# A change to a kernel

A Trainium2 kernel in raw Bass. Each change is traced through the code before it is run; then its result is given, and at the end why.

## The inputs

From the reference program:

~~~python
kernel_name = 'mk_sandwich_d1_jaxref_r8_d37a5f'
~~~

The reference program's inputs, by name, type and shape:

~~~text
L0_attn_x: float32 [1, 2048, 128]
L0_attn_Wq: float32 [128, 128]
L0_attn_bq: float32 [128]
L0_attn_Wk: float32 [128, 128]
L0_attn_bk: float32 [128]
L0_attn_Wv: float32 [128, 128]
L0_attn_bv: float32 [128]
L0_attn_Wo: float32 [128, 128]
L0_attn_bo: float32 [128]
L0_ffn_Wqkv: float32 [6, 128, 3072]
L0_ffn_q_scale: float32 [6, 64]
L0_ffn_k_scale: float32 [6, 64]
L0_ffn_Wo: float32 [6, 1024, 128]
L0_ffn_ln_g: float32 [6, 128]
L0_ffn_ln_b: float32 [6, 128]
L0_ffn_W1: float32 [6, 128, 682]
L0_ffn_b1: float32 [6, 682]
L0_ffn_W2: float32 [6, 341, 128]
L0_ffn_b2: float32 [6, 128]
~~~

## The kernel

This version passes the check below. Parts that the changes do not touch are left out, as marked.

~~~python
from contextlib import ExitStack
import numpy as np
import concourse.bass as bass
from concourse import mybir
F32 = mybir.dt.float32
BF16 = mybir.dt.bfloat16
ALU = mybir.AluOpType
ACT = mybir.ActivationFunctionType
AX = mybir.AxisListType
P = 128
T, C = 2048, 128
NT = T // P
EPS = 1e-5
H1, D1 = 16, 8
HG, NHG = 4, 4
NPAIR = 9
ROWS = NPAIR * D1
QC = 512
NQC = T // QC
SCALE1 = 1.0 / float(np.sqrt(np.float32(D1)))
L, H, DH, W = 6, 16, 64, 32
INNER = H * DH
FF = int(C * 4 * 2 / 3)
WPT = P // W
NTILE = L * NT
PHASES = 4
QK_SCALE = 8.0
NEG = -3.0e38
# ... lines 29 to 52 left out
    before = np.where(a[None, :] < a[:, None], NEG, 0)
# ... lines 54 to 78 left out
CLOSING = {NTILE: (0, 8), NTILE + 1: (8, 14)}
LAST = (14, 16)
LEAD = 70
CLOSE = 26
CHUNKS = ((0, 1), (1, 2), (2, 4))
def items_of(unit):
    pieces = [("max", unit, h, t, c) for t in range(4 * unit, 4 * unit + 4) for h in range(HG) for c in range(1 + (t >= NT // 2))]
    return pieces + [("turn", unit)]
# ... lines 87 to 94 left out
    def busy(engine, start, cost):
        clock[engine] = max(clock[engine], start) + cost
        return clock[engine]
# ... lines 98 to 118 left out
        begin, _, what = min(can, key=lambda c: (max(c[0], clock["pe"] + 8), c[1], c[2]))
# ... lines 120 to 154 left out
    after = [(CLOSE, "yT", 0)]
# ... lines 156 to 159 left out
    for s, what, c in sorted(after, key=lambda i: (i[0], i[1] != "xT", i[2])):
# ... lines 161 to 164 left out
def build(nc, a, out):
    steps, order = schedule()
    NS = len(steps)
    index = {i: n for n, i in enumerate(i for u in range(NQC) for i in items_of(u))}
    NPC = len(index)
    nc.disable_value_cache = True
    with ExitStack() as ctx:
        def sb(name, shape, dt=F32):
            return ctx.enter_context(nc.sbuf_tensor(name, shape, dt))
        def sem(name):
            return ctx.enter_context(nc.semaphore(name))
        bank = ctx.enter_context(nc.psum_tensor("bank", [P, 8, 512], F32))
        qk_parts = nc.dram_tensor("qk_parts", (2, 3, P, T), BF16, kind="Internal").ap()
        max_parts = nc.dram_tensor("max_parts", (NHG * NQC, 3, HG * 4, P), BF16, kind="Internal").ap()
# ... lines 179 to 203 left out
        arena = sb("arena", [P, 30976])
        used = [0]
        def part(*shape, dt=F32):
            size = int(np.prod(shape)) // (2 if dt == BF16 else 1)
            v = arena[:, used[0]:used[0] + size]
            used[0] += size
            assert used[0] <= 30976, used
            if dt != F32:
                v = v.bitcast(dt)
            if len(shape) == 1:
                return v
            names = "abcdef"[:len(shape)]
            return v.rearrange(f"p ({' '.join(names)}) -> p {' '.join(names)}",
                               **{n: d for n, d in zip(names[1:], shape[1:])})
        qst = part(2, HG, T, dt=BF16)
        kst = part(2, HG, T, dt=BF16)
        ring = part(8, QC)
        _ = part(QC, 4)
# ... lines 222 to 228 left out
        mpart = part(3, P, dt=BF16)[0:HG * 4]
# ... lines 230 to 234 left out
        raw_q, raw_k = arena[:, 12288:14336], arena[:, 4096:6144]
        parts_q, parts_k = ([arena[:, o + 1024 * i:o + 1024 * (i + 1)].bitcast(BF16) for i in range(3)]
                            for o in (14336, 17408))
        z = arena[:, 0:2048].rearrange("p (t c) -> p t c", t=NT)
        zsq = arena[:, 2048:4096].rearrange("p (t c) -> p t c", t=NT)
        y1T = arena[:, 10752:11776].rearrange("p (c n) -> p c n", c=2)
        stage_1 = used[0]
        table = part(PHASES, L, 2, 2, DH)
# ... lines 243 to 282 left out
        exp_done = sem("exp_done")
# ... lines 284 to 305 left out
        logv_ready = sem("logv_ready")
        max_in = sem("max_in")
        max_out = sem("max_out")
        max_step = sem("max_step")
        mpart_ready = sem("mpart_ready")
        negm_ready = sem("negm_ready")
        oT_read = sem("oT_read")
        oT_ready = sem("oT_ready")
        o_read = sem("o_read")
        ones_in = sem("ones_in")
        out_done = sem("out_done")
        pT_read = sem("pT_read")
        pT_ready = sem("pT_ready")
        parts_out = [sem(f"parts_out_{b}") for b in range(4)]
        first_in = [sem(f"first_in_{c}") for c in range(len(CHUNKS))]
        parts_ready = sem("parts_ready")
        pattern_ready = sem("pattern_ready")
        piece_read = sem("piece_read")
        piece_ready = sem("piece_ready")
        pv_done = sem("pv_done")
        pv_ready = sem("pv_ready")
        qT_read = sem("qT_read")
        qT_ready = sem("qT_ready")
        q_copied = sem("q_copied")
        q_cos = sem("q_cos")
        q_floor = sem("q_floor")
        q_ln = sem("q_ln")
        q_norm = sem("q_norm")
        q_proj = sem("q_proj")
        q_rn = sem("q_rn")
        q_rot = sem("q_rot")
        q_sin = sem("q_sin")
# ... lines 338 to 352 left out
        score_ready = sem("score_ready")
        sqrt_ready = sem("sqrt_ready")
        stack_clear = sem("stack_clear")
        stack_in = sem("stack_in")
        sumsq_ready = sem("sumsq_ready")
# ... lines 358 to 394 left out
        NCONST = 12
        NSTACK = 19
        block = ctx.enter_context(nc.Block())
        def weights_q(sp, l):
            sp.dma_start(wqk[:, 0:INNER], a["L0_ffn_Wqkv"][l, :, 0:INNER]).then_inc(wq_loaded, 16)
        def weights_k(sp, l):
            sp.dma_start(wqk[:, INNER:2 * INNER], a["L0_ffn_Wqkv"][l, :, INNER:2 * INNER]).then_inc(wk_loaded, 16)
        def weights_qk(sp, l):
            weights_q(sp, l)
            weights_k(sp, l)
        def weights_v(sp, l):
            sp.dma_start(wv[:, :], a["L0_ffn_Wqkv"][l, :, 2 * INNER:3 * INNER]).then_inc(wv_loaded, 16)
        def weights_o(sp, l):
            sp.dma_start(wo[:, :, :], a["L0_ffn_Wo"][l].rearrange("(k p) n -> p k n", p=P)).then_inc(wo_loaded, 16)
        def weights_1(sp, l):
            sp.dma_start(w1[:, :], a["L0_ffn_W1"][l]).then_inc(w1_loaded, 16)
        def weights_2(sp, l):
            sp.dma_start(w2[:, 0:2], a["L0_ffn_W2"][l, 0:2 * P].rearrange("(k p) n -> p k n", p=P)).then_inc(w2_loaded, 16)
            sp.dma_start(w2[0:FF - 2 * P, 2], a["L0_ffn_W2"][l, 2 * P:FF]).then_inc(w2_loaded, 16)
        def biases(sp):
            with nc.allow_non_contiguous_dma(reason="biases by partition, once"):
                for i in range(2):
                    for c in range(3):
                        m = min(P, FF - P * c)
                        src = a["L0_ffn_b1"][:, FF * i + P * c:FF * i + P * c + m].rearrange("l p -> p l")
                        sp.dma_start(b1[0:m, :, i, c], src).then_inc(bias_in, 16)
                sp.dma_start(b2[:, :], a["L0_ffn_b2"].rearrange("l c -> c l")).then_inc(bias_in, 16)
        def wait(eng, what, value):
            if not isinstance(value, int) or value > 0:
                eng.wait_ge(what, value)
        def idle(pe, n):
            for _ in range(2 * n):
                pe.wait_ge(identb_ready, 1)
        def on(n, lag):
            return not isinstance(n, int) or 0 <= n - lag < NTILE
        def at(t, l, lag):
            return (t - lag) % NT, l - (1 if t < lag else 0)
        def flat(eng, it):
            for n in range(NTILE + 4):
                it(n, n % NT, n // NT)
        def tab(l, t, s, cs):
            return table[:, t % PHASES, bass.ds(l, 1), s, cs, :]
        def turned_back(t):
            return t > 0 and t % PHASES == 0
        def passes(t, l):
            full = NT - NT // PHASES
            return full * l + sum(i % PHASES != 0 for i in range(t))
        def returns(t, l):
            full = NT // PHASES - 1
            return full * l + sum(turned_back(i) for i in range(t))
        def first_query(qc, kt):
            return P * max(0, kt - QC // P * qc) if qc else 0
        def stack(eng, g, slot, sides, lo, hi, done):
            for s in sides:
                dst = kst if s else qst
                for i in range(3):
                    for j in range(3):
                        r = (3 * i + j) * D1
                        part = qk_parts[s, j if s else i].rearrange("(g h d) t -> d g h t", g=NHG, h=HG)
                        eng.dma_start(dst[r:r + D1, bass.ds(slot, 1), :, lo:hi], part[:, bass.ds(g, 1), :, lo:hi]).then_inc(done, 16)
        def clear_maxima(eng, slot, done):
            eng.dma_start(qst[ROWS:ROWS + 3, bass.ds(slot, 1)],
                          a["c_zeros"].rearrange("r (s h t) -> r s h t", s=1, h=HG)).then_inc(done, 16)
        def ones_row(eng, slot, done):
            eng.dma_start(kst[ROWS:ROWS + 3, slot], a["c_ones"].rearrange("r (h t) -> r h t", h=HG)).then_inc(done, 16)
        @block.sync
        def _(sp):
            sp.dma_start(x[:, :, :], a["L0_attn_x"].rearrange("b (t p) c -> p (b t) c", p=P)).then_inc(x_in, 16)
            for i, n in enumerate("qkvo"):
                sp.dma_start(w_in[:, i, :], a[f"L0_attn_W{n}"]).then_inc(w_in_in, 16)
            for i, n in enumerate("qk"):
                sp.dma_start(b_qk[:, i:i + 1], a[f"L0_attn_b{n}"].rearrange("(p o) -> p o", o=1)).then_inc(w_in_in, 16)
            for i, n in enumerate("vo"):
                sp.dma_start(b_vo[:, i, :], a[f"L0_attn_b{n}"].partition_broadcast(P)).then_inc(w_in_in, 16)
            def parts(b):
                cols = slice(QC * b, QC * b + QC)
                for s, p3 in ((0, parts_q), (1, parts_k)):
                    for i in range(3):
                        sp.wait_ge(parts_ready, 6 * b + 3 * s + i + 1)
                        sp.dma_start(qk_parts[s, i, :, cols], p3[i][:, cols]).then_inc(parts_out[b], 16)
            def maxima(g, slot, u):
                sp.wait_ge(mpart_ready, NQC * g + u + 1)
                unit = max_parts[bass.ds(NQC * g + u, 1)]
                sp.dma_start(unit.rearrange("g i m q -> m (g i) q"), mpart).then_inc(max_out, 16)
                sp.wait_ge(max_out, 16 * (NQC * g + u + 1))
                wait(sp, max_in, 16 * (NQC * g + u))
                sp.dma_start(qst[ROWS:ROWS + 3, bass.ds(slot, 1), :, QC * u:QC * u + QC],
                             unit.rearrange("g i (h t) q -> i g h (t q)", h=HG)).then_inc(max_in, 16)
            sp.wait_ge(stack_clear, 2)
            ones_row(sp, 0, first_in[0])
            clear_maxima(sp, 0, first_in[0])
            for c, (lo, hi) in enumerate(CHUNKS):
                for b in range(lo, hi):
                    parts(b)
                for b in range(lo, hi):
                    sp.wait_ge(parts_out[b], 96)
                stack(sp, 0, 0, (0,), QC * lo, QC * hi, first_in[c])
            for k, what, *i in order:
                if what == "turn":
                    maxima(k, k % 2, i[0])
            weights_qk(sp, 0)
            weights_v(sp, 0)
            weights_o(sp, 0)
            weights_1(sp, 0)
            weights_2(sp, 0)
            biases(sp)
            def copied(n, m):
                par = n % 2
                wait(sp, v_read, 2 * n + m + 1)
                for odd in range(2):
                    r = DH * odd
                    sp.dma_start(vv[r:r + W, par, 2 * m], vv[r:r + W, par, 2 * m + 1]).then_inc(v_copied, 16)
                    if m == 0:
                        sp.dma_start(vv[r + W:r + 2 * W, par, 2], vv[r + W:r + 2 * W, par, 1]).then_inc(v_copied, 16)
            def passed(n):
                wait(sp, pv_ready, n)
                wait(sp, v_passed, 32 * n)
                for odd in range(2):
                    r = DH * odd + W
                    sp.dma_start(vv[r:r + W, 1 - n % 2, 0], vv[r:r + W, n % 2, 3]).then_inc(v_passed, 16)
            def ends_layer(m):
                return 0 <= m < NTILE and m % NT == NT - 1 and m // NT + 1 < L
            for n in range(NTILE + 3):
                if ends_layer(n):
# ... lines 519 to 533 left out
                    sp.wait_ge(k_proj, n + 1)
                    weights_k(sp, n // NT + 1)
                if ends_layer(n - 3):
                    sp.wait_ge(w2_ready, n - 2)
                    weights_2(sp, (n - 3) // NT + 1)
                if n < NTILE:
                    wait(sp, v_copied, 96 * n)
                    copied(n, 0)
            for lo, hi in (*CLOSING.values(), LAST):
                sp.wait_ge(all_done, hi)
                sp.dma_start(out.rearrange("b (t p) c -> p (b t) c", p=P)[:, lo:hi], x[:, lo:hi, :]).then_inc(out_done, 16)
            sp.wait_ge(out_done, 16 * (len(CLOSING) + 1))
        @block.gpsimd
        def _(gp):
            gp.dma_start(ident[:, :], a["c_ident"]).then_inc(ident_in, 16)
            for dst, n in ((rot[:, :, :], "rot"), (back[:, :], "back"), (centre[:, :], "centre"), (mean[:, :], "mean"),
                           (pattern[:, :, :], "pattern"), (select[:, :, :], "select"),
                           (trik, "tri_k"), (triq, "tri_q")):
                gp.dma_start(dst, a[f"c_{n}"]).then_inc(const_in, 16)
            with nc.allow_non_contiguous_dma(reason="a column a layer"):
                gp.dma_start(ln_g[:, :], a["L0_ffn_ln_g"].rearrange("l c -> c l")).then_inc(const_in, 16)
                gp.dma_start(ln_b[:, :], a["L0_ffn_ln_b"].rearrange("l c -> c l")).then_inc(const_in, 16)
            for i, n in enumerate(("q_scale", "k_scale")):
                gp.dma_start(qks[:, i], a[f"L0_ffn_{n}"].partition_broadcast(P)).then_inc(const_in, 16)
            gp.memset(arena[64:P, 0:4096], 0.0).then_inc(stack_clear, 1)
            gp.memset(arena[64:P, 8192:12288], 0.0).then_inc(stack_clear, 1)
            for b in range(4):
                gp.wait_ge(parts_out[b], 96)
            gp.wait_ge(v_ready, 4)
            gp.memset(arena[64:P, 4096:8192], 0.0).then_inc(stack_clear, 1)
            gp.memset(arena[64:P, 12288:16384], 0.0).then_inc(stack_clear, 1)
            gp.wait_ge(stack_clear, 4)
            gp.memset(one[:, :], 1.0).then_inc(stack_clear, 1)
            gp.wait_ge(const_in, 16 * NCONST)
            gp.wait_ge(stack_clear, 5)
            half = DH // 2
            for ph in range(PHASES):
                for s in range(2):
                    for cs, o, i, m in ((0, 0, 0, DH), (1, 0, half, half), (1, half, 0, half)):
                        gp.tensor_tensor(table[:, ph, :, s, cs, i:i + m], qks[:, s, :, i:i + m],
                                         rot[:, ph, 2 * s + cs:2 * s + cs + 1, o:o + m].to_broadcast([P, L, m]),
                                         ALU.mult).then_inc(table_ready, 1)
            gp.wait_ge(table_ready, 6 * PHASES)
            ones_row(gp, 1, ones_in)
            for g in range(1, NHG):
                if g >= 2:
                    gp.wait_ge(pv_done, NS * (g - 1))
                stack(gp, g, g % 2, (0, 1), 0, T, stack_in)
                clear_maxima(gp, g % 2, stack_in)
            gp.wait_ge(oT_read, NHG * NQC)
            gp.memset(kT, 0.0).then_inc(tiles_clear, 1)
            gp.memset(vv, 0.0).then_inc(tiles_clear, 1)
            def it(n, t, l):
                def sine(s, copied, rotated, done):
                    gp.wait_ge(copied, n + 1)
                    wait(gp, rotated, n)
                    gp.tensor_tensor(rots[:, s], raw_qk[:, s], tab(l, t, s, 1).to_broadcast([P, H, DH]), ALU.mult).then_inc(done, 1)
                if on(n, 0):
                    sine(0, q_copied, q_rot, q_sin)
                    wait(gp, k_ss, n)
                    gp.tensor_tensor(sq, raw_qk[:, 0], raw_qk[:, 0], ALU.mult).then_inc(q_sq, 1)
# ... lines 595 to 597 left out
                    gp.tensor_tensor(halves(qkr[:, 0]), halves(qkr[:, 0]), halves(rots[:, 0])[:, :, ::-1, :], ALU.add).then_inc(q_rot, 1)
                if on(n, 0) and t % PHASES:
                    gp.wait_ge(kT_read, 2 * n)
                    wait(gp, s_ready, n - 1)
                    last = kT[:, 1 - t % 2, :, P:P + W]
                    gp.tensor_tensor(kT[:, t % 2, :, 0:W], last, one[:, :].unsqueeze(2).to_broadcast([P, 8, W]), ALU.mult).then_inc(k_passed, 1)
                if on(n, 0):
                    gp.wait_ge(k_copied, n + 1)
                    gp.wait_ge(q_ss, n + 1)
                    gp.tensor_tensor(sq, raw_qk[:, 1], raw_qk[:, 1], ALU.mult).then_inc(k_sq, 1)
                    sine(1, k_copied, k_rot, k_sin)
            flat(gp, it)
        @block.scalar
        def _(act):
            def norm_sqrt(i):
                act.wait_ge(sumsq_ready, i + 1)
                act.activation(stat[:, 5, :], stat[:, 4, :], ACT.Sqrt).then_inc(sqrt_ready, 1)
            norm_sqrt(0)
            for b in range(4):
                act.wait_ge(xnT_ready, b + 1)
                act.activation(xnT[:, 512 * b:512 * b + 512], bank[:, b, :], ACT.Copy).then_inc(xnT_read, 1)
            act.wait_ge(w_in_in, 128)
            for b in range(4):
                for s, raw in ((0, raw_q), (1, raw_k)):
                    act.wait_ge(qk_ready, 2 * b + s + 1)
                    act.activation(raw[:, 512 * b:512 * b + 512], bank[:, (4 - 4 * s) + b, :], ACT.Identity,
                                   bias=b_qk[:, s:s + 1]).then_inc(qk_read, 1)
            act.wait_ge(stack_clear, 2)
            for c, (lo, hi) in enumerate(CHUNKS):
                for b in range(lo, hi):
                    act.wait_ge(parts_out[b], 96)
                stack(act, 0, 0, (1,), QC * lo, QC * hi, first_in[c])
            def exps(k):
                for s, (qc, kt) in enumerate(steps):
                    lo = first_query(qc, kt)
                    for h in range(HG):
                        u = HG * s + h
                        act.wait_ge(score_ready, HG * NS * k + u + 1)
                        if h == 0:
                            act.wait_ge(pv_done, NS * k + (s - 1 if s >= 2 else 0))
                        act.activation(ring[:, u % 8, lo:QC], bank[:, 4 + u % 3, lo:QC], ACT.Exp,
                                       scale=SCALE1).then_inc(exp_done, 1)
                    if k == NHG - 1 and s > CLOSE and (s - CLOSE) % 2 == 0:
                        if (s - CLOSE - 2) // 2 < 2 * (NQC - 1):
                            scale((s - CLOSE - 2) // 2)
            def token_major(i, lo, hi):
                act.wait_ge(last_ready, i + 1)
                for h in range(2):
                    act.activation(x[:, lo:hi, 64 * h:64 * h + 64], bank[:, h, 0:64 * (hi - lo)].rearrange("p (t c) -> p t c", c=64),
                                   ACT.Copy).then_inc(last_read, 1)
            def final_scale(i, lo, hi):
                j = 2 * NQC + i
                act.wait_ge(mean_square, j + 1)
                act.activation(stat[:, 5, lo:hi], stat[:, 4, lo:hi], ACT.Ln).then_inc(mean_log, 1)
                act.wait_ge(mean_log, j + 1)
                act.activation(stat[:, 2, lo:hi], stat[:, 5, lo:hi], ACT.Exp, scale=-0.5).then_inc(scale_ready, 1)
            def scale(i):
                c = slice(4 * (i // 2), 4 * (i // 2) + 4)
                act.wait_ge(mean_square, i + 1)
                act.activation(stat[:, 5, c], stat[:, 4, c], ACT.Ln).then_inc(mean_log, 1)
                act.wait_ge(mean_log, i + 1)
                act.activation(stat[:, 2, c], stat[:, 5, c], ACT.Exp, scale=-0.5).then_inc(scale_ready, 1)
            act.add_instruction(mybir.InstLoadActFuncSet(name=nc.get_next_instruction_name(), act_func_set_id=6))
            for k in range(NHG):
                exps(k)
            for i in range(2 * (NQC - 1), 2 * NQC):
                scale(i)
            act.wait_ge(small_ready, 1)
            def it(n, t, l):
                def copied(s, projected, sined, squared, done):
                    act.wait_ge(projected, n + 1)
                    wait(act, sined, n)
                    wait(act, squared, n)
                    act.activation(raw_qk[:, s].rearrange("p h d -> p (h d)"),
                                   bank[:, 2 * s:2 * s + 2, :].rearrange("p b n -> p (b n)"), ACT.Copy).then_inc(done, 1)
                def values(k, m):
                    act.wait_ge(v_proj, 2 * k + m + 1)
                    wait(act, pv_ready, k - 1)
                    wait(act, v_copied, 96 * (k - 1))
                    wait(act, v_passed, 32 * (k - 1))
                    act.activation(vv[:, (t + m) % 2, 2 * m + 1], bank[:, 7, :].rearrange("p (k d) -> p k d", k=8),
                                   ACT.Copy).then_inc(v_read, 1)
                def inverse_norm(s, summed, normed, floor, ln, done):
                    act.wait_ge(summed, n + 1)
                    act.activation(floored[:, s], ss[:, s], ACT.Relu, bias=below[:, 0:1]).then_inc(floor, 1)
                    act.wait_ge(floor, n + 1)
                    act.activation(logs[:, s], floored[:, s], ACT.Ln, bias=tiny[:, 0:1]).then_inc(ln, 1)
                    act.wait_ge(ln, n + 1)
                    wait(act, normed, n)
                    act.activation(rn[:, s], logs[:, s], ACT.Exp, scale=-0.5).then_inc(done, 1)
                def turned(b, src, dst, ready, value, done):
                    act.wait_ge(ready, value)
                    act.activation(dst, bank[:, src + b, :].rearrange("p (k t) -> p k t", k=4), ACT.Copy).then_inc(done, 1)
                if n in CLOSING:
                    token_major(n - NTILE, *CLOSING[n])
                if on(n, 0):
                    copied(0, q_proj, q_sin, q_sq, q_copied)
                if on(n, 3):
# ... lines 696 to 702 left out
                    wait(act, a_ready, n - 3)
                    act.activation(xn2[:, :], xcg[:, :], ACT.Identity, bias=ln_b[:, bass.ds(at(t, l, 3)[1], 1)]).then_inc(ln_ready, 1)
                if on(n, 1):
                    values(n - 1, 1)
# ... lines 707 to 716 left out
                if on(n, 3):
                    act.wait_ge(gate_ready, n - 2)
                    wait(act, hT_ready, 3 * (n - 3))
                    for c in range(3):
                        m = min(P, FF - P * c)
                        act.activation(gg[0:m, c, :], bank[0:m, 7, P * c:P * c + P], ACT.Gelu,
                                       bias=b1[0:m, bass.ds(at(t, l, 3)[1], 1), 1, c]).then_inc(gelu_ready, 1)
                act.add_instruction(mybir.InstLoadActFuncSet(name=nc.get_next_instruction_name(), act_func_set_id=6))
                if n in CLOSING:
# ... lines 726 to 742 left out
                if on(n, 1):
                    wait(act, pv_ready, n - 1)
                    turned(1, 4, probT[:, 4:8, :], pT_ready, 2 * (n - 1) + 2, pT_read)
                if on(n, 0) and turned_back(t):
                    act.wait_ge(back_ready, returns(t, l) + 1)
                    wait(act, s_ready, n - 1)
                    act.activation(kT[:, t % 2, :, 0:W], bank[:, 6, P:P + 8 * W].rearrange("p (k t) -> p k t", k=8),
                                   ACT.Copy).then_inc(back_read, 1)
                if on(n, 1):
                    turned(0, 4, probT[:, 0:4, :], pT_ready, 2 * (n - 1) + 2, pT_read)
                if on(n, 0):
                    inverse_norm(1, k_ss, k_norm, k_floor, k_ln, k_rn)
            flat(act, it)
            token_major(len(CLOSING), *LAST)
            final_scale(len(CLOSING), *LAST)
        @block.tensor
        def _(pe):
# ... lines 760 to 775 left out
                last = mm(bank[:, 4 + t // 4, P * (t % 4):P * (t % 4) + P], xnT[:, P * t:P * t + P], w_in[:, 2, :],
                          start=True, stop=True)
                if t % 4 == 3:
                    last.then_inc(v_ready, 1)
            def scores_for_max(g, slot, item):
                _, u, h, t, c = item
                i = index[item]
                if i == 0:
                    if isinstance(g, int) and g == 1:
                        pe.wait_ge(ones_in, 16)
                    if g:
                        pe.wait_ge(stack_in, 16 * NSTACK * g)
                if g == 0 and (h, t % 4, c) == (0, 0, 0):
                    for n, (first, _) in enumerate(CHUNKS):
                        if first == u:
                            pe.wait_ge(first_in[n], 16 * (18 + 2 * (n == 0)))
                wait(pe, piece_read, NPC * g + i - 1)
                keys = P * (t + 1)
                lo, hi = 1024 * c, min(keys, 1024 * (c + 1))
                for j in range(lo, hi, 512):
                    n = min(512, hi - j)
                    b = 2 * (i % 2) + (j - lo) // 512
                    diagonal = j + n == keys
                    last = mm(bank[:, b, 0:n], qst[:, bass.ds(slot, 1), h, P * t:P * t + P],
                              kst[:, bass.ds(slot, 1), h, j:j + n], start=True, stop=True)
                    if diagonal:
                        last = mm(bank[:, b, n - P:n], identb[:, :], triq, start=False, stop=True, skip_group_check=True)
                last.then_inc(piece_ready, 1)
            def turn_maxima(g, item):
                i = index[item]
                pe.wait_ge(negm_ready, NQC * g + item[1] + 1)
                pe.transpose(bank[0:HG * 4, 2 * (i % 2), 0:P], negm[:, 0:HG * 4], ident[:, :]).then_inc(piece_ready, 1)
            def scores(k, slot, s, h):
                qc, kt = steps[s]
                lo = first_query(qc, kt)
                if (kt, h) == (0, 0):
                    pe.wait_ge(max_in, 16 * (NQC * k + qc + 1))
                u = HG * s + h
                b = 4 + u % 3
                pe.wait_ge(exp_done, HG * NS * k + (u - 2 if u >= 3 else 0))
                r = kt - QC // P * qc
                last = mm(bank[:, b, lo:QC], kst[:, bass.ds(slot, 1), h, P * kt:P * kt + P],
                          qst[:, bass.ds(slot, 1), h, QC * qc + lo:QC * qc + QC], start=True, stop=True)
                if r >= 0:
                    hi = P * (r + 1)
                    last = mm(bank[:, b, lo:hi], identb[:, :], trik[:, QC - hi + lo:QC], start=False, stop=True,
                              skip_group_check=True)
                last.then_inc(score_ready, 1)
            def values(k, s):
                qc, kt = steps[s]
                lo = first_query(qc, kt)
                pe.wait_ge(exp_done, HG * NS * k + HG * (s + 1))
                if s == 0:
                    pe.wait_ge(vcur_ready, k + 1)
                if kt == 0:
                    pe.wait_ge(oT_read, NQC * k + qc)
                for h in range(HG):
                    last = mm(bank[32 * h:32 * h + D1 + 1, 7, lo:QC], vcur[:, kt, h, :], ring[:, (HG * s + h) % 8, lo:QC],
                              start=kt == 0, stop=True, skip_group_check=True)
                last.then_inc(pv_done, 1)
            def turn_output(k, qc):
                pe.wait_ge(o_read, NQC * k + qc + 1)
                for i in range(4):
                    last = pe.transpose(bank[:, 7, P * i:P * i + P], o_sb[:, P * i:P * i + P], ident[:, :])
                last.then_inc(oT_ready, 1)
# ... lines 841 to 843 left out
            for k, what, *i in order:
# ... lines 845 to 850 left out
                elif what == "max":
                    scores_for_max(k, k % 2, (what, *i))
                elif what == "turn":
                    turn_maxima(k, (what, *i))
                elif what == "yT":
                    c = i[0]
                    if c == 0:
                        pe.wait_ge(piece_read, NHG * NPC)
                    pe.wait_ge(oT_read, NQC * k + c + 1)
                    wait(pe, yT_read, c)
                    for t in range(4):
# ... lines 862 to 871 left out
                elif what == "xT":
                    c = i[0]
                    if c == NQC - 1:
                        idle(pe, 113)
                    pe.wait_ge(x_norm, 4 * c + 4)
# ... lines 877 to 884 left out
            def it(n, t, l):
                own = slice(P * t, P * t + P)
                def columns(s, b):
                    if t == 6:
                        return (128, 128, 128, 128)
                    if (s, b) == (1, 1) and not turned_back(t):
                        return (256, 128, 128)
                    return (256, 256)
                def project(s, b):
                    lo = 0
                    for m in columns(s, b):
                        o = 1024 * s + 512 * b + lo
                        last = mm(bank[:, 2 * s + b, lo:lo + m], resid[:, own], wqk[:, o:o + m], start=True, stop=True)
                        lo += m
                    return last
                def finish(lo, hi):
                    pe.wait_ge(qT_read, 2 * NTILE)
                    pe.wait_ge(x_done, 2 * (NTILE - NT + hi))
                    if lo:
                        pe.wait_ge(last_read, 2)
                    for t in range(lo, hi):
                        for h in range(2):
                            r = 64 * h
                            last = pe.transpose(bank[:, h, 64 * (t - lo):64 * (t - lo) + 64],
                                                resid[r:r + 64, P * t + h:P * t + h + P], ident[r:r + 64, r:r + 64])
                    last.then_inc(last_ready, 1)
                def turn(src, out, b, done):
                    for i in range(4 * b, 4 * b + 4):
                        last = pe.transpose(bank[:, out + b, P * (i % 4):P * (i % 4) + P],
                                            src[:, i].rearrange("p h d -> p (h d)"), ident[:, :])
                    last.then_inc(done, 1)
                def value_projection(tv, m):
                    wv2 = wv[:, :].rearrange("p (k h d) -> p k h d", h=2, d=DH)
                    keys = resid[:, P * tv + 2 * W * m:P * tv + 2 * W * m + 2 * W]
                    for i in range(4):
                        for odd in range(2):
                            last = mm(bank[DH * odd:DH * odd + DH, 7, P * i:P * i + P], keys, wv2[:, 2 * i:2 * i + 2, odd, :],
                                      start=True, stop=True)
                    last.then_inc(v_proj, 1)
                def project_output(half):
                    for i in range(4 * half, 4 * half + 4):
                        last = mm(bank[:, 2, 0:P], wo[:, i, :], attT[:, i, :], start=i == 0, stop=i == 7, skip_group_check=True)
                    return last
                def hidden(i, b, done):
                    for c in range(3):
                        m = min(P, FF - P * c)
                        last = mm(bank[0:m, b, P * c:P * c + P], w1[:, FF * i + P * c:FF * i + P * c + m], xn2[:, :],
                                  start=True, stop=True)
                    last.then_inc(done, 1)
# ... lines 934 to 988 left out
                if on(n, 1):
# ... lines 990 to 996 left out
                    for odd in range(2):
                        r = slice(DH * odd, DH * odd + DH) if ts else slice(0, P)
                        mm(bank[:, 4 + odd, :], select[r, 1 if ts else 0, :], pattern8[r, 1 if ts else 0], start=True, stop=True)
                    k5 = kT[:, ts % 2].rearrange("p k (w c) -> p k w c", c=W)
# ... lines 1001 to 1021 left out
                if on(n, 0):
                    pe.wait_ge(q_norm, n + 1)
                    turn(pairs(qkr[:, 0]), 0, 1, qT_ready)
                    pe.wait_ge(wv_loaded, 16 * (l + 1))
                    wait(pe, v_read, 2 * n)
                    wait(pe, gelu_ready, 3 * (n - 2))
                    value_projection(t, 0)
                    turn(pairs(qkr[:, 0]), 0, 0, qT_ready)
                if on(n, 2):
                    tk = at(t, l, 2)[0]
# ... lines 1032 to 1034 left out
                if on(n, 1):
                    pe.wait_ge(s_exp, n)
                    turn(prob, 4, 0, pT_ready)
                    turn(prob, 4, 1, pT_ready)
                if on(n, 0) and turned_back(t):
                    pe.wait_ge(kT_read, 2 * n)
                    wait(pe, xsq_ready, n - 1)
                    mm(bank[:, 6, P:P + 8 * W], back[:, :], kT[:, 1 - t % 2, :, P:P + W], start=True, stop=True).then_inc(back_ready, 1)
            flat(pe, it)
            pe.wait_ge(x_done, 2 * NTILE)
            pe.wait_ge(last_read, 2 * len(CLOSING))
            lo, hi = LAST
            for t in range(lo, hi):
# ... lines 1048 to 1053 left out
        def _(ve):
            count = [0]
            def step(ins):
                count[0] += 1
                ins.then_inc(vec_step, 1)
                ve.wait_ge(vec_step, count[0])
            def over(s, n):
                return stat[:, s, :].unsqueeze(2).to_broadcast([P, NT, n])
            def norm(i, src, dst, work):
                step(ve.tensor_reduce(stat[:, 0, :], src, AX.X, ALU.add))
                step(ve.tensor_scalar(stat[:, 1, :], stat[:, 0, :], -1.0 / C, None, ALU.mult))
                step(ve.tensor_tensor(dst, src, over(1, C), ALU.add))
                step(ve.tensor_tensor(work, dst, dst, ALU.mult))
                step(ve.tensor_reduce(stat[:, 3, :], work, AX.X, ALU.add))
                ve.tensor_scalar(stat[:, 4, :], stat[:, 3, :], 1.0 / C, EPS, ALU.mult, ALU.add).then_inc(sumsq_ready, 1)
                ve.wait_ge(sqrt_ready, i + 1)
                step(ve.reciprocal(stat[:, 4, :], stat[:, 5, :]))
            ve.wait_ge(x_in, 16)
            norm(0, x[:, :, :], xn, raw_q.rearrange("p (t c) -> p t c", t=NT))
            ve.tensor_tensor(xn, xn, over(4, C), ALU.mult).then_inc(xn_ready, 1)
            ve.wait_ge(ident_in, 16)
            ve.tensor_copy(identb[:, :], ident[:, :]).then_inc(identb_ready, 1)
            step(ve.memset(vaug[:, :, :, D1:D1 + 1], 1.0))
            step(ve.memset(pmax, NEG))
            step(ve.memset(negm, 0.0))
            ve.wait_ge(const_in, 16 * NCONST)
            for i in range(2):
                ve.tensor_copy(pattern8[:, i], pattern[:, i:i + 1, :].to_broadcast([P, 8, 2 * W])).then_inc(pattern_ready, 1)
            for b in range(4):
                cols = slice(QC * b, QC * b + QC)
                for s, raw, p3 in ((0, raw_q, parts_q), (1, raw_k, parts_k)):
                    ve.wait_ge(qk_read, 2 * b + s + 1)
                    for i in range(3):
                        ve.tensor_copy(p3[i][:, cols], raw[:, cols]).then_inc(parts_ready, 1)
                        if i < 2:
                            ve.wait_ge(parts_ready, 6 * b + 3 * s + i + 1)
                            step(ve.tensor_tensor(raw[:, cols], raw[:, cols], p3[i][:, cols], ALU.subtract))
            ve.wait_ge(w_in_in, 128)
            for b in range(4):
                ve.wait_ge(v_ready, b + 1)
                bias = b_vo[:, 0:1, :].rearrange("p o (h d) -> p o h d", h=H1).to_broadcast([P, 4, H1, D1])
                ve.tensor_tensor(vaug[:, 4 * b:4 * b + 4, :, 0:D1],
                                 bank[:, 4 + b, :].rearrange("p (t h d) -> p t h d", t=4, h=H1), bias, ALU.add).then_inc(vaug_ready, 1)
            ve.wait_ge(vaug_ready, 4)
            ve.memset(bank[:, 7, :], 0.0).then_inc(vaug_ready, 1)
            ve.wait_ge(vaug_ready, 5)
            def max_piece(g, item):
                _, u, h, t, c = item
                i = index[item]
                n = min(P * (t + 1) - 1024 * c, 1024)
                ve.wait_ge(piece_ready, NPC * g + i + 1)
                src = bank[:, 2 * (i % 2):2 * (i % 2) + 2, :].rearrange("p b n -> p (b n)")[:, 0:n]
                m = HG * 4 * u + 4 * h + t % 4
                ve.tensor_reduce(pmax[:, m, c:c + 1], src, AX.X, ALU.max).then_inc(piece_read, 1)
            def split_maxima(g, item):
                u, i = item[1], index[item]
                done = NQC * g + u
                turned = bank[0:HG * 4, 2 * (i % 2), 0:P]
                ve.wait_ge(piece_read, NPC * g + i)
# ... lines 1113 to 1116 left out
                ve.wait_ge(piece_ready, NPC * g + i + 1)
                wait(ve, max_out, 16 * done)
                ve.tensor_copy(mpart[:, 0, :], turned).then_inc(max_step, 1)
                ve.wait_ge(max_step, 4 * done + 2)
                ve.tensor_tensor(mrest, turned, mpart[:, 0, :], ALU.subtract).then_inc(piece_read, 1)
                ve.wait_ge(piece_read, NPC * g + i + 1)
                ve.tensor_copy(mpart[:, 1, :], mrest).then_inc(max_step, 1)
                ve.wait_ge(max_step, 4 * done + 3)
                ve.tensor_tensor(mrest, mrest, mpart[:, 1, :], ALU.subtract).then_inc(max_step, 1)
                ve.wait_ge(max_step, 4 * done + 4)
                ve.tensor_copy(mpart[:, 2, :], mrest).then_inc(mpart_ready, 1)
            y = kept[:, :, :].rearrange("p t (g h d) -> p t g h d", g=NHG, h=HG)
            def close(b):
                c = slice(4 * b, 4 * b + 4)
                each = lambda s: stat[:, s, c].unsqueeze(2).to_broadcast([P, 4, C])
                def chunk_norm(i, src, dst):
                    step(ve.tensor_reduce(stat[:, 0, c], src, AX.X, ALU.add))
                    step(ve.tensor_scalar(stat[:, 1, c], stat[:, 0, c], -1.0 / C, None, ALU.mult))
                    step(ve.tensor_tensor(dst, src, each(1), ALU.add))
                    step(ve.tensor_tensor(zsq[:, c], dst, dst, ALU.mult))
                    step(ve.tensor_reduce(stat[:, 3, c], zsq[:, c], AX.X, ALU.add))
                    ve.tensor_scalar(stat[:, 4, c], stat[:, 3, c], 1.0 / C, EPS, ALU.mult, ALU.add).then_inc(mean_square, 1)
                    ve.wait_ge(scale_ready, i + 1)
# ... lines 1140 to 1143 left out
                chunk_norm(2 * b, z[:, c], z[:, c])
                step(ve.tensor_tensor(z[:, c], z[:, c], each(2), ALU.mult))
                step(ve.tensor_tensor(kept[:, c, :], x[:, c, :], z[:, c], ALU.add))
                chunk_norm(2 * b + 1, kept[:, c, :], x[:, c, :])
                for t in range(4 * b, 4 * b + 4):
                    ve.tensor_scalar(x[:, t, :], x[:, t, :], stat[:, 2, t:t + 1], None, ALU.mult).then_inc(x_norm, 1)
            def group_values(k):
                ve.tensor_copy(vcur, vaug[:, :, bass.ds(HG * k, HG), :]).then_inc(vcur_ready, 1)
            group_values(0)
            for k, what, *i in order:
                if what == "pv":
                    qc, kt = steps[i[0]]
                    if kt == QC // P * (qc + 1) - 1:
                        ve.wait_ge(pv_done, NS * k + i[0] + 1)
                        wait(ve, oT_ready, NQC * k + qc)
                        ve.tensor_copy(o_sb, bank[:, 7, :]).then_inc(o_read, 1)
                        if i[0] == NS - 1 and k + 1 < NHG:
                            group_values(k + 1)
                elif what == "out":
                    qc = i[0]
                    o = bank[:, 7, :].rearrange("p (t h d) -> p t h d", t=4, h=HG)
                    r = rden.rearrange("p (t h o) -> p t h o", t=4, h=HG)
                    ve.wait_ge(oT_ready, NQC * k + qc + 1)
                    wait(ve, oT_read, NQC * k + qc)
                    ve.reciprocal(r, o[:, :, :, D1:D1 + 1]).then_inc(den_ready, 1)
                    ve.wait_ge(den_ready, NQC * k + qc + 1)
                    dst = y[:, 4 * qc:4 * qc + 4, bass.ds(k, 1), :, :].rearrange("p t g h d -> p t (g h) d")
                    ve.tensor_tensor(dst, o[:, :, :, 0:D1], r.to_broadcast([P, 4, HG, D1]), ALU.mult).then_inc(oT_read, 1)
                elif what == "max":
# ... lines 1173 to 1198 left out
            def by_head(v):
                return v.rearrange("p (h k) -> p h k", h=2)
            def it(n, t, l):
                def cosine(s, copied, turned, done):
                    ve.wait_ge(copied, n + 1)
                    wait(ve, turned, 2 * n)
                    ve.tensor_tensor(qkr[:, s], bank[:, 2 * s:2 * s + 2, :].rearrange("p b (h d) -> p (b h) d", d=DH),
                                     tab(l, t, s, 0).to_broadcast([P, H, DH]), ALU.mult).then_inc(done, 1)
                def sum_squares(s, squared, scaled, done):
                    ve.wait_ge(squared, n + 1)
                    wait(ve, scaled, n)
                    ve.tensor_reduce(ss[:, s], sq, AX.X, ALU.add).then_inc(done, 1)
                def rotated(s, cosined, sined, done):
                    ve.wait_ge(cosined, n + 1)
                    ve.wait_ge(sined, n + 1)
                    halves = lambda v: v.rearrange("p h (u f) -> p h u f", u=2)
                    ve.tensor_tensor(halves(qkr[:, s]), halves(qkr[:, s]), halves(rots[:, s])[:, :, ::-1, :], ALU.add).then_inc(done, 1)
                def normalised(k, s, rotated, scaled, done):
                    ve.wait_ge(rotated, k + 1)
                    ve.wait_ge(scaled, k + 1)
                    ve.tensor_tensor(qkr[:, s], qkr[:, s], rn[:, s].unsqueeze(2).to_broadcast([P, H, DH]), ALU.mult).then_inc(done, 1)
# ... lines 1220 to 1259 left out
                if on(n, 1):
# ... lines 1261 to 1263 left out
                    wait(ve, pT_ready, 2 * (n - 1))
                    ve.tensor_tensor(p4, s4, by_head(smax).unsqueeze(3).to_broadcast([P, 2, 8, 2 * W]), ALU.subtract).then_inc(s_sub, 1)
                if on(n, 3):
                    tg, lg = at(t, l, 3)
# ... lines 1268 to 1281 left out
            def final_sums(i, lo, hi):
                c = slice(lo, hi)
                ve.wait_ge(last_read, 2 * i + 2)
                step(ve.tensor_reduce(stat[:, 0, c], x[:, c, :], AX.X, ALU.add))
                step(ve.tensor_scalar(stat[:, 1, c], stat[:, 0, c], -1.0 / C, None, ALU.mult))
                step(ve.tensor_tensor(z[:, c], x[:, c, :], stat[:, 1, c].unsqueeze(2).to_broadcast([P, hi - lo, C]), ALU.add))
                step(ve.tensor_tensor(zsq[:, c], z[:, c], z[:, c], ALU.mult))
                step(ve.tensor_reduce(stat[:, 3, c], zsq[:, c], AX.X, ALU.add))
                ve.tensor_scalar(stat[:, 4, c], stat[:, 3, c], 1.0 / C, EPS, ALU.mult, ALU.add).then_inc(mean_square, 1)
            def final_rows(i, lo, hi):
                ve.wait_ge(scale_ready, 2 * NQC + i + 1)
                for t in range(lo, hi):
                    ve.scalar_tensor_tensor(out=x[:, t, :], in0=z[:, t, :], scalar=stat[:, 2, t:t + 1], in1=kept[:, t, :],
                                            op0=ALU.mult, op1=ALU.add).then_inc(all_done, 1)
# ... lines 1296 to 1299 left out
_INS = ["L0_attn_x"] + [f"L0_attn_{k}{n}" for n in "qkvo" for k in "Wb"] + [
    f"L0_ffn_{n}" for n in ("Wqkv", "q_scale", "k_scale", "Wo", "ln_g", "ln_b", "W1", "b1", "W2", "b2")]
def kernel(**inputs):
# ... lines 1303 to 1307 left out
    for name, v in data.items():
        arrays[f"in_{name}"] = v
        aps[name] = nc.dram_tensor(f"in_{name}", v.shape, mybir.dt.from_np(v.dtype), kind="ExternalInput").ap()
        if v.dtype == np.uint16:
            aps[name] = aps[name].bitcast(BF16)
    out = nc.dram_tensor("out_0", (1, T, C), F32, kind="ExternalOutput").ap()
# ... lines 1314 to 1317 left out
~~~

## The check

Each version is built for the chip and then run in the instruction-level simulator with its race detector on. The run must end, and the outputs must be finite and agree with the reference within bounds. A version can fail by a data race, a semaphore race, a deadlock, NaN or inf, wrong values, a read of memory that it has not written, or a refusal by the build. The simulator fills memory that was never written with NaN and refuses most reads of bytes that still belong to an earlier tile.

## Change 1, to the kernel above

~~~diff
--- before.py
+++ after.py
@@ -319,6 +319,11 @@
         parts_out = [sem(f"parts_out_{b}") for b in range(4)]
         first_in = [sem(f"first_in_{c}") for c in range(len(CHUNKS))]
         parts_ready = sem("parts_ready")
+        first_keys = [sem(f"first_keys_{c}") for c in range(len(CHUNKS))]
+        part_1 = sem("part_1")
+        part_2 = sem("part_2")
+        less_1 = sem("less_1")
+        less_2 = sem("less_2")
         pattern_ready = sem("pattern_ready")
         piece_read = sem("piece_read")
         piece_ready = sem("piece_ready")
@@ -457,6 +462,14 @@
                           a["c_zeros"].rearrange("r (s h t) -> r s h t", s=1, h=HG)).then_inc(done, 16)
         def ones_row(eng, slot, done):
             eng.dma_start(kst[ROWS:ROWS + 3, slot], a["c_ones"].rearrange("r (h t) -> r h t", h=HG)).then_inc(done, 16)
+        def maxima(eng, g, slot, u):
+            eng.wait_ge(mpart_ready, NQC * g + u + 1)
+            unit = max_parts[bass.ds(NQC * g + u, 1)]
+            eng.dma_start(unit.rearrange("g i m q -> m (g i) q"), mpart).then_inc(max_out, 16)
+            eng.wait_ge(max_out, 16 * (NQC * g + u + 1))
+            wait(eng, max_in, 16 * (NQC * g + u))
+            eng.dma_start(qst[ROWS:ROWS + 3, bass.ds(slot, 1), :, QC * u:QC * u + QC],
+                         unit.rearrange("g i (h t) q -> i g h (t q)", h=HG)).then_inc(max_in, 16)
         @block.sync
         def _(sp):
             sp.dma_start(x[:, :, :], a["L0_attn_x"].rearrange("b (t p) c -> p (b t) c", p=P)).then_inc(x_in, 16)
@@ -470,16 +483,8 @@
                 cols = slice(QC * b, QC * b + QC)
                 for s, p3 in ((0, parts_q), (1, parts_k)):
                     for i in range(3):
-                        sp.wait_ge(parts_ready, 6 * b + 3 * s + i + 1)
+                        sp.wait_ge((parts_ready, part_1, part_2)[i], 2 * b + s + 1)
                         sp.dma_start(qk_parts[s, i, :, cols], p3[i][:, cols]).then_inc(parts_out[b], 16)
-            def maxima(g, slot, u):
-                sp.wait_ge(mpart_ready, NQC * g + u + 1)
-                unit = max_parts[bass.ds(NQC * g + u, 1)]
-                sp.dma_start(unit.rearrange("g i m q -> m (g i) q"), mpart).then_inc(max_out, 16)
-                sp.wait_ge(max_out, 16 * (NQC * g + u + 1))
-                wait(sp, max_in, 16 * (NQC * g + u))
-                sp.dma_start(qst[ROWS:ROWS + 3, bass.ds(slot, 1), :, QC * u:QC * u + QC],
-                             unit.rearrange("g i (h t) q -> i g h (t q)", h=HG)).then_inc(max_in, 16)
             sp.wait_ge(stack_clear, 2)
             ones_row(sp, 0, first_in[0])
             clear_maxima(sp, 0, first_in[0])
@@ -490,8 +495,8 @@
                     sp.wait_ge(parts_out[b], 96)
                 stack(sp, 0, 0, (0,), QC * lo, QC * hi, first_in[c])
             for k, what, *i in order:
-                if what == "turn":
-                    maxima(k, k % 2, i[0])
+                if what == "turn" and (k, i[0]) != (0, 0):
+                    maxima(sp, k, k % 2, i[0])
             weights_qk(sp, 0)
             weights_v(sp, 0)
             weights_o(sp, 0)
@@ -546,6 +551,8 @@
         @block.gpsimd
         def _(gp):
             gp.dma_start(ident[:, :], a["c_ident"]).then_inc(ident_in, 16)
+            gp.memset(arena[64:P, 0:4096], 0.0).then_inc(stack_clear, 1)
+            gp.memset(arena[64:P, 8192:12288], 0.0).then_inc(stack_clear, 1)
             for dst, n in ((rot[:, :, :], "rot"), (back[:, :], "back"), (centre[:, :], "centre"), (mean[:, :], "mean"),
                            (pattern[:, :, :], "pattern"), (select[:, :, :], "select"),
                            (trik, "tri_k"), (triq, "tri_q")):
@@ -555,11 +562,13 @@
                 gp.dma_start(ln_b[:, :], a["L0_ffn_ln_b"].rearrange("l c -> c l")).then_inc(const_in, 16)
             for i, n in enumerate(("q_scale", "k_scale")):
                 gp.dma_start(qks[:, i], a[f"L0_ffn_{n}"].partition_broadcast(P)).then_inc(const_in, 16)
-            gp.memset(arena[64:P, 0:4096], 0.0).then_inc(stack_clear, 1)
-            gp.memset(arena[64:P, 8192:12288], 0.0).then_inc(stack_clear, 1)
-            for b in range(4):
-                gp.wait_ge(parts_out[b], 96)
+            gp.wait_ge(stack_clear, 2)
+            for c, (lo, hi) in enumerate(CHUNKS):
+                for b in range(lo, hi):
+                    gp.wait_ge(parts_out[b], 96)
+                stack(gp, 0, 0, (1,), QC * lo, QC * hi, first_keys[c])
             gp.wait_ge(v_ready, 4)
+            gp.wait_ge(mpart_ready, 1)
             gp.memset(arena[64:P, 4096:8192], 0.0).then_inc(stack_clear, 1)
             gp.memset(arena[64:P, 12288:16384], 0.0).then_inc(stack_clear, 1)
             gp.wait_ge(stack_clear, 4)
@@ -576,6 +585,8 @@
             gp.wait_ge(table_ready, 6 * PHASES)
             ones_row(gp, 1, ones_in)
             for g in range(1, NHG):
+                if g == 1:
+                    gp.wait_ge(max_in, 32)
                 if g >= 2:
                     gp.wait_ge(pv_done, NS * (g - 1))
                 stack(gp, g, g % 2, (0, 1), 0, T, stack_in)
@@ -616,17 +627,22 @@
             for b in range(4):
                 act.wait_ge(xnT_ready, b + 1)
                 act.activation(xnT[:, 512 * b:512 * b + 512], bank[:, b, :], ACT.Copy).then_inc(xnT_read, 1)
+            def rest(j):
+                for i, less, j, done in ((1, less_1, j, part_1), (2, less_2, j - 1, part_2)):
+                    if 0 <= j < 2 * NQC:
+                        raw, p3 = ((raw_q, parts_q), (raw_k, parts_k))[j % 2]
+                        cols = slice(QC * (j // 2), QC * (j // 2) + QC)
+                        act.wait_ge(less, j + 1)
+                        act.activation(p3[i][:, cols], raw[:, cols], ACT.Copy).then_inc(done, 1)
             act.wait_ge(w_in_in, 128)
             for b in range(4):
                 for s, raw in ((0, raw_q), (1, raw_k)):
                     act.wait_ge(qk_ready, 2 * b + s + 1)
                     act.activation(raw[:, 512 * b:512 * b + 512], bank[:, (4 - 4 * s) + b, :], ACT.Identity,
                                    bias=b_qk[:, s:s + 1]).then_inc(qk_read, 1)
-            act.wait_ge(stack_clear, 2)
-            for c, (lo, hi) in enumerate(CHUNKS):
-                for b in range(lo, hi):
-                    act.wait_ge(parts_out[b], 96)
-                stack(act, 0, 0, (1,), QC * lo, QC * hi, first_in[c])
+                    rest(2 * b + s - 1)
+            rest(7)
+            rest(8)
             def exps(k):
                 for s, (qc, kt) in enumerate(steps):
                     lo = first_query(qc, kt)
@@ -657,6 +673,7 @@
                 act.activation(stat[:, 5, c], stat[:, 4, c], ACT.Ln).then_inc(mean_log, 1)
                 act.wait_ge(mean_log, i + 1)
                 act.activation(stat[:, 2, c], stat[:, 5, c], ACT.Exp, scale=-0.5).then_inc(scale_ready, 1)
+            maxima(act, 0, 0, 0)
             act.add_instruction(mybir.InstLoadActFuncSet(name=nc.get_next_instruction_name(), act_func_set_id=6))
             for k in range(NHG):
                 exps(k)
@@ -788,7 +805,8 @@
                 if g == 0 and (h, t % 4, c) == (0, 0, 0):
                     for n, (first, _) in enumerate(CHUNKS):
                         if first == u:
-                            pe.wait_ge(first_in[n], 16 * (18 + 2 * (n == 0)))
+                            pe.wait_ge(first_in[n], 16 * (9 + 2 * (n == 0)))
+                            pe.wait_ge(first_keys[n], 16 * 9)
                 wait(pe, piece_read, NPC * g + i - 1)
                 keys = P * (t + 1)
                 lo, hi = 1024 * c, min(keys, 1024 * (c + 1))
@@ -1079,15 +1097,23 @@
             ve.wait_ge(const_in, 16 * NCONST)
             for i in range(2):
                 ve.tensor_copy(pattern8[:, i], pattern[:, i:i + 1, :].to_broadcast([P, 8, 2 * W])).then_inc(pattern_ready, 1)
+            def second(j):
+                b, s = j // 2, j % 2
+                raw, p3 = ((raw_q, parts_q), (raw_k, parts_k))[s]
+                cols = slice(QC * b, QC * b + QC)
+                ve.wait_ge(part_1, j + 1)
+                ve.tensor_tensor(raw[:, cols], raw[:, cols], p3[1][:, cols], ALU.subtract).then_inc(less_2, 1)
             for b in range(4):
                 cols = slice(QC * b, QC * b + QC)
                 for s, raw, p3 in ((0, raw_q, parts_q), (1, raw_k, parts_k)):
                     ve.wait_ge(qk_read, 2 * b + s + 1)
-                    for i in range(3):
-                        ve.tensor_copy(p3[i][:, cols], raw[:, cols]).then_inc(parts_ready, 1)
-                        if i < 2:
-                            ve.wait_ge(parts_ready, 6 * b + 3 * s + i + 1)
-                            step(ve.tensor_tensor(raw[:, cols], raw[:, cols], p3[i][:, cols], ALU.subtract))
+                    j = 2 * b + s
+                    ve.tensor_copy(p3[0][:, cols], raw[:, cols]).then_inc(parts_ready, 1)
+                    ve.wait_ge(parts_ready, j + 1)
+                    ve.tensor_tensor(raw[:, cols], raw[:, cols], p3[0][:, cols], ALU.subtract).then_inc(less_1, 1)
+                    if j:
+                        second(j - 1)
+            second(7)
             ve.wait_ge(w_in_in, 128)
             for b in range(4):
                 ve.wait_ge(v_ready, b + 1)
~~~

### Trace

1. The hunks in order.
- Five names of semaphores are added: `first_keys[3]`, `part_1`, `part_2`, `less_1`, `less_2`.
- `maxima` moves out of the sync block and takes an engine. It touches `mpart`, `max_parts`, `qst` rows 72 to 74, `max_out` and `max_in`.
- `parts(b)` on SP waits on `parts_ready`, `part_1` or `part_2` at `2*b + s + 1`.
- SP skips the turn (0, 0).
- The first two gpsimd memsets move ahead of the constant DMAs.
- gpsimd issues the group 0 key stacks on `first_keys[c]`, then waits for `mpart_ready` 1 before the second memsets.
- gpsimd waits for `max_in` 32 before group 1.
- ScalarE gains `rest(j)` and loses its stacks with the waits on `stack_clear` 2 and `parts_out[0..3]` 96. It also gains `maxima(act, 0, 0, 0)` before the exps.
- TensorE waits for `first_in` at 16*(9+2) or 16*9, and for `first_keys` at 144.
- VectorE keeps part 0 and both subtractions. Its copies for parts 1 and 2 go to ScalarE.

2. Does `rest(j)` rebind `j` wrongly? The tuple of tuples is built before the loop starts, so its entries hold j and j-1 of the argument. `rest(-1)` does nothing. `rest(0)` does part 1 of job 0. `rest(3)` does part 1 of job 3 and part 2 of job 2. `rest(7)` does part 1 of job 7 and part 2 of job 6. `rest(8)` does part 2 of job 7 only. Each semaphore reaches 8.

3. Do ScalarE and VectorE block each other?
- First trips: VectorE copies job 0 after `qk_read` 1 and sets `parts_ready` 1 and `less_1` 1. ScalarE writes job 1's raw, setting `qk_read` 2, then `rest(0)` meets `less_1` 1 and sets `part_1` 1. VectorE does job 1, then `second(0)` meets `part_1` 1 and sets `less_2` 1.
- Middle: ScalarE sets `qk_read` 5, then `rest(3)` needs `less_1` 4 and `less_2` 3. VectorE gives `less_1` 4 in job 3, and `second(2)` right after gives 3, needing `part_1` 3 from `rest(2)`.
- Last: `rest(7)` needs `less_1` 8 and `less_2` 7, both from VectorE's job 7 trip. `second(7)` needs `part_1` 8, set by the first half of `rest(7)`. `rest(8)` then meets `less_2` 8. No cycle exists.

4. Is raw overwritten while being read? The first subtraction follows `parts_ready` j+1. ScalarE reads raw after `less_1` j+1, the second subtraction follows `part_1` j+1, and the last copy follows `less_2` j+1. Both engines are strict FIFO and the cross-engine edges are on completion. The new copies have one SBUF source and an SBUF destination, and ScalarE may access both.

5. Does SP read finished parts? Job number is 2b+s. Parts 0, 1 and 2 are gated by three semaphores, each at 2b+s+1, which is exactly that job. For b=3, s=1 all three are 8. `parts_out[b]` gets six DMAs, 96.

6. Counts of the stacks. One side is 9 DMAs, 144. SP's `first_in[0]` adds `ones_row` and `clear_maxima`, giving 176 = 16*11; the other chunks give 144. `first_keys[c]` gets 144. These equal the new TensorE waits.

7. Are the key stacks ordered after the memset of `kst` slot 0? `kst` slot 0 is arena 8192:12288. `gp.wait_ge(stack_clear, 2)` precedes the gpsimd DMAs, which closes it. The moved memsets had no wait before them in the old code either, so no ordering was lost.

8. Second memsets: 4096:8192 covers `raw_k`, and 12288:16384 covers `raw_q` and two parts of q. All four `parts_out` waits remain inside the chunk loop, and each implies `part_2` for that block. The raw readers are finished.

9. Can the new gpsimd waits hang? `mpart_ready` 1 needs the pieces of unit 0, hence chunk 0's keys, issued earlier on gpsimd. `max_in` 32 needs unit 1, whose keys are also issued earlier. Group 1's stacks are not needed for group 0's units.

10. `max_out` with two issuers. ScalarE's DMA makes 16. SP's unit 1 DMA needs `mpart_ready` 2, and VectorE's `wait(ve, max_out, 16 * done)` at 16 comes before it. For `max_in`, SP waits for 16 before its own second DMA. The increments are ordered.

11. The removed waits on ScalarE need their purpose checked. Arena offsets: `qst` takes 2*4*2048/2 = 8192 words, `kst` up to 16384, and `ring` 8*512 = 4096 words, 16384:20480. `parts_q` begins at 14336, so `parts_q[2]` is 16384:17408. `parts_k` is 17408:20480. `ring` therefore lies exactly on `parts_q[2]` and all of `parts_k`, which SP's DMAs read as sources.

12. What orders `act.activation(ring[:, u % 8, lo:QC], ...)` after those reads? Formerly ScalarE itself waited for every `parts_out[b]` at 96. The turn (0, 0) also sat on SP behind all four waits, so `max_in` 16 carried the same order. Both edges are gone. `rest(8)` only proves that the parts were written.

13. Remaining path for the first exp: `score_ready` 1 comes from TensorE after `max_in` 16. That comes from ScalarE's `maxima` after `mpart_ready` 1, from unit 0's pieces, from `first_in[0]` and `first_keys[0]`. These stand behind `parts_out[0]` only. Ring slot 1 is 16896:17408, which is `parts_q[2]` columns 1024:2048, blocks 2 and 3. SP's reads of those count on `parts_out[2]` and `parts_out[3]`, which this path never meets.

14. Could another edge close it? If TensorE had begun unit 2 before its first scores, `first_keys[2]` would imply `parts_out[2]` and `[3]`. That order is made by `schedule`, whose deciding lines are left out. No printed wait gives it. The `pv_done` wait at step 0 is for 0. VectorE's pieces carry no `parts_out` edge.

15. Weighing: handshakes, counts and semaphore order hold. The standing fault is ScalarE's exp output in `ring` against SP's still unordered DMA reads of `parts_q[2]` and `parts_k`. It should be met as a data race if scores of query block 0 are scheduled before unit 2's pieces. Only the unseen order could rescue it, so the forecast is a data race, with real doubt.

Verdict before the run: it fails with a data race (chance of passing: 39 in 100).

### Result

The version failed with a data race.

~~~text
RaceCondition: Single-core race (core 0)
WRITE(arena) without proper synchronization with prior op READ(arena) that updates parts_out_2 to 48, but this WRITE only waited on parts_out_2 >= 0. The prior op is SDMA packets on HWDGE queue of SP (qSPDynamicHW) engines 0,1,2,3,4,5,6,7,8,9,10,11,12,13,14,15 (#43 on engine 0).
Prior Instruction I-113 :  SP DMACopy wait:S[part_2]>=5 out=[dt.bfloat16@qk_parts_set+525312:[[2048, 128], [1, 512]]] in=[dt.bfloat16@arena_set+33792:[[61952, 128], [1, 512]]] queue=qSPDynamicHW mode=Copy oob_is_err=True cce_op=AluOpType.bypass single_packet=False ant_dge_precooked=True  update:S[parts_out_2]+=16
Current Instruction I-3321 : ACT Activation wait:S[score_ready]>=2 out=[dt.float32@arena_set+16896:[[30976, 128], [1, 512]]] in=[dt.float32@bank_set+2560:[[4096, 128], [1, 512]], 0, 0.3535533966440824, 0] func=ActivationFunctionType.Exp  update:S[exp_done]++1
~~~

## Trying a fix

Step 13 found this fault. The WRITE is I-3321 on ScalarE, ring slot 1 at 16896; the READ is I-113 on SP, `parts_q[2]` block 2, updating `parts_out_2`. ScalarE must wait for all four `parts_out` before `exps`, but after `maxima`, which writes no ring.

~~~diff
--- before.py
+++ after.py
@@ -675,4 +675,6 @@
                 act.activation(stat[:, 2, c], stat[:, 5, c], ACT.Exp, scale=-0.5).then_inc(scale_ready, 1)
             maxima(act, 0, 0, 0)
+            for b in range(4):
+                act.wait_ge(parts_out[b], 96)
             act.add_instruction(mybir.InstLoadActFuncSet(name=nc.get_next_instruction_name(), act_func_set_id=6))
             for k in range(NHG):
~~~

Each `parts_out[b]` gets six increments of 16, so 96 proves that every part has been read before any ring write. SP issues those DMAs before its turns and needs only `rest(8)` and earlier work from ScalarE, so no cycle arises. The moved `maxima` keeps its place. The remaining risk is a second race that the first one hid, perhaps on PSUM banks whose waits are left out; it seems small. Chance of passing: 88 in 100.

The patched version passed the check.

The run confirms that the four waits remove the reported race and expose no other; the patched version was not run on a chip. The patch cures the fault. "must wait [...] but after `maxima`" is too strict: waits before it would order the ring writes too, but hold unit 0's maxima. The exp into slot 0 now also waits for blocks 2 and 3, though that slot lies on blocks 0 and 1 of `parts_q[2]`.

## Why change 1 failed

The deciding rule is the Trainium skill's DMA page: only the full completion count shows that a transfer is done. Before the change, two orders supplied it: ScalarE's own waits ahead of its key stacks, and the turn (0, 0) on SP behind the same waits. A chip is exposed too: a late DMA could send exp results to `qk_parts` as part of q. Whether and how often a chip shows it was not measured.

The trace in hindsight. Steps 11 to 13 decided it and hold. Step 14 rested on the left-out `schedule` and left open whether unit 2's pieces come before the first scores; the result settles that nothing ordered this exp after block 2's read. The trace named no second fault, and the patched version showed none.

To carry over. When a wait for a DMA's completion leaves an engine, list what that engine, and the engines that its semaphores release, do later: every write to bytes that the DMA reads, and every access to bytes that it writes. Find the completion wait that still orders each one. Here the DMAs at issue stayed on SP; only the waits for them left ScalarE, together with its key stacks. A semaphore that says the source was written does not say it has been read.
